# A change to a kernel

A Trainium2 kernel in raw Bass. Each change is traced through the code before it is run; then its result is given, and at the end why.

## The inputs

From the reference program:

~~~python
kernel_name = 'mk_lm_tower_d4_tok_ids512_r4_7ccc0a'
~~~

The reference program's inputs, by name, type and shape:

~~~text
x: int32 [8, 512]
L0_tok_conv_w: float32 [128, 8000, 3]
L0_attn_W_q: float32 [128, 128]
L0_attn_W_k: float32 [128, 128]
L0_attn_W_v: float32 [512, 128]
L0_attn_W_out: float32 [128, 512]
L0_ffn_gfc1_w: float32 [128, 128]
L0_ffn_gfc1_b: float32 [128]
L0_ffn_gfc2_w: float32 [8, 128]
L0_ffn_gfc2_b: float32 [8]
L0_ffn_W1: float32 [512, 128]
L0_ffn_b1: float32 [512]
L0_ffn_W2: float32 [128, 512]
L0_ffn_b2: float32 [128]
L0_ffn_ln_g: float32 [128]
L0_ffn_ln_b: float32 [128]
L0_ffn_tv_W1: float32 [8, 512, 128]
L0_ffn_tv_b1: float32 [8, 512]
L0_ffn_tv_W2: float32 [8, 128, 512]
L0_ffn_tv_b2: float32 [8, 128]
L0_ffn_tv_ln_g: float32 [8, 128]
L0_ffn_tv_ln_b: float32 [8, 128]
L1_attn_W_Q: float32 [128, 128]
L1_attn_W_K: float32 [128, 128]
L1_attn_W_V: float32 [128, 128]
L1_attn_W_G: float32 [128, 128]
L1_attn_W_O: float32 [128, 128]
L1_attn_gn_weight: float32 [128]
L1_attn_gn_bias: float32 [128]
L1_ffn_gate_weight: float32 [1, 128, 8]
L1_ffn_experts: float32 [8, 128, 128]
L2_attn_Wx: float32 [128, 64]
L2_attn_Wt: float32 [128, 64]
L2_attn_bt: float32 [64]
L2_attn_Wa: float32 [64, 1]
L2_attn_ba: float32 [1]
L2_ffn_router_w: float32 [8, 128]
L2_ffn_w_gate: float32 [8, 128, 256]
L2_ffn_w_up: float32 [8, 128, 256]
L2_ffn_w_down: float32 [8, 256, 128]
L3_attn_W: float32 [384, 128]
L3_attn_b: float32 [384]
L3_ffn_gate_w: float32 [64, 128]
L3_ffn_w1: float32 [64, 128, 64]
L3_ffn_w3: float32 [64, 128, 64]
L3_ffn_w2: float32 [64, 64, 128]
L3_ffn_sw1: float32 [128, 128]
L3_ffn_sw3: float32 [128, 128]
L3_ffn_sw2: float32 [128, 128]
~~~

## The kernel

This version passes the check below. Parts that the changes do not touch are left out, as marked.

~~~python
import numpy as np
import concourse.bass as bass
from concourse import mybir
from contextlib import ExitStack
F32 = mybir.dt.float32
I32 = mybir.dt.int32
U32 = mybir.dt.uint32
ALU = mybir.AluOpType
ACT = mybir.ActivationFunctionType
AX = mybir.AxisListType
P = 128
B, T, D = 8, 512, 128
NC_ = T // P
NT = B * NC_
# ... lines 15 to 18 left out
PAIRS = B // 2
# ... lines 20 to 29 left out
    def sb(self, name, shape, dtype=F32):
        return self.enter_context(self.nc.sbuf_tensor(name, shape, dtype))
# ... lines 32 to 36 left out
    def __init__(self, ctx, nc, name, per=0):
        self.sem = ctx.semaphore(name)
# ... lines 39 to 41 left out
def shape_constants():
# ... lines 43 to 48 left out
    out = {
# ... lines 50 to 57 left out
        "ones": np.ones((P, T)),
# ... lines 59 to 64 left out
class Memory:
    def __init__(self, ctx, nc, dram):
        self.ctx, self.nc, self.dram = ctx, nc, dram
        self.h_more = self.sb("h", [P, NT + 2 * NC_, D])
        self.h = self.h_more[:, 0:NT, :]
        self.bank = [ctx.enter_context(nc.psum_tensor(f"bank{n}", [P, T], F32)) for n in range(8)]
# ... lines 71 to 73 left out
    def sb(self, name, shape, dtype=F32):
        return self.ctx.enter_context(self.nc.sbuf_tensor(name, shape, dtype))
# ... lines 76 to 79 left out
    def load(self, layer, name):
        src = self.dram[name]
        self.load_log.append(name)
        t = layer.enter_context(self.nc.sbuf_tensor(f"w_{name}_{len(self.load_log)}", list(src.shape), src.dtype))
        s = layer.semaphore(f"loaded_{name}_{len(self.load_log)}")
# ... lines 85 to 90 left out
    def __init__(self, ctx, nc, m, tag, slots=(0, 1), tiles=NC_):
# ... lines 92 to 134 left out
def conv_attention_and_modulated_ffn(ctx, nc, m):
    S = range(2)
    w = m.w
    sig = lambda name, per=0: Signal(ctx, nc, "la_" + name, per)
# ... lines 139 to 146 left out
    ids = m.sb("ids", [P, NT], I32)
# ... lines 148 to 150 left out
    rows = m.big[:, 0:NT * TAPS * D].rearrange("p (n k) -> p n k", n=NT)
# ... lines 152 to 194 left out
    sig = lambda name, per=0: Signal(ctx, nc, "mf_" + name, per)
# ... lines 196 to 208 left out
    with nc.Block() as block:
        @block.sync
        def _(sp):
            for _, t, s, src in loads + rest + late:
# ... lines 213 to 216 left out
            for _, t, s, src in gate_loads:
# ... lines 218 to 221 left out
            for _, t, s, src in ahead:
# ... lines 223 to 226 left out
            for _, t, s, src in beside:
                sp.dma_start(t, src).then_inc(s, 16)
        @block.gpsimd
        def _(pool):
            pool.dma_start(ids[:, :], m.dram["ids"]).then_inc(ids_in.sem, 16)
            pool.wait_ge(ids_in.sem, 16)
            for n in range(NT):
# ... lines 234 to 255 left out
        def _(dve):
# ... lines 257 to 275 left out
            def totals(i):
                for s in S:
                    dve.wait_ge(k_phi.sem, k_phi.at(i, s + 1))
                    nc.vector.tensor_tensor_scan(EX[s][:, 0, :], w["ones"][:, :], KT(i, s), 0.0, ALU.mult, ALU.add).then_inc(z_sb.sem, 1)
# ... lines 280 to 358 left out
            def inputs(i):
# ... lines 360 to 374 left out
                for s in S:
                    nc.vector.tensor_scalar(gb2[s][:, :], w["ones"][:, 0:P], grow[:, 2 * i + s:2 * i + s + 1], w["gate_row"][:, 1:2],
# ... lines 377 to 403 left out
            for n in ("ones", "causal", "pair_mask", "parity"):
# ... lines 405 to 473 left out
        def _(act):
# ... lines 475 to 557 left out
        def _(pe):
# ... lines 559 to 744 left out
            for name, _, s, _ in loads:
# ... lines 746 to 830 left out
def retention_and_balanced_experts(ctx, nc, m):
    S = range(2)
    sig = lambda name, per: Signal(ctx, nc, "re_" + name, per)
# ... lines 834 to 878 left out
    sig = lambda name, per=0: Signal(ctx, nc, "be_" + name, per)
# ... lines 880 to 888 left out
    sig = lambda name, per=0: Signal(ctx, nc, "ap_" + name, per)
    axt_ps, axt_sb, kq_ps, kq_sb = sig("xt_ps"), sig("xt_sb"), sig("kq_ps"), sig("kq_sb")
    AB = m.bank[2:4]
    o = NT * (D + 1)
# ... lines 893 to 895 left out
    with nc.Block() as block:
        @block.sync
        def _(sp):
            for _, t, sem, src in late + ahead:
                sp.dma_start(t[:, :], src).then_inc(sem, 16)
        @block.gpsimd
        def _(pool):
# ... lines 903 to 927 left out
        def _(dve):
# ... lines 929 to 998 left out
            def selected(h):
# ... lines 1000 to 1005 left out
                link(nc.vector.tensor_tensor_scan(PRE[0:HE, :], w["ones"][0:HE, :], EQ[0:HE, :], 0.0, ALU.mult, ALU.add))
# ... lines 1007 to 1090 left out
            def some(count):
                for _ in range(count):
# ... lines 1093 to 1119 left out
        def _(act):
# ... lines 1121 to 1191 left out
        def _(pe):
# ... lines 1193 to 1308 left out
            def columns(h, k):
# ... lines 1310 to 1314 left out
                nc.tensor.matmul(OB[0][:, 0:NC_ * HE], w["ones"][:, 0:P], G8[h][:, :], start=True, stop=True).then_inc(col_ps.sem, 1)
# ... lines 1316 to 1413 left out
    def __init__(self, ctx, nc, m, tag, rows, E, per=1):
# ... lines 1415 to 1440 left out
def attention_and_experts(ctx, nc, m):
# ... lines 1442 to 1451 left out
    sig = lambda name, per: Signal(ctx, nc, "aa_" + name, per)
    XA = m.big[:, 0:NT * (D + 1)].rearrange("p (n d) -> p n d", d=D + 1)
    o = NT * (D + 1)
# ... lines 1455 to 1476 left out
    sig = lambda name, per: Signal(ctx, nc, "rf_" + name, per)
# ... lines 1478 to 1505 left out
    COUNT = PAIRS * NC_
    norm_c = Norm(ctx, nc, m, "bp", slots=(2, 3))
    sig = lambda name: Signal(ctx, nc, "bp_" + name, 2)
# ... lines 1509 to 1518 left out
    with nc.Block() as block:
        @block.sync
        def _(sp):
            for _, t, sem, src in late + ahead:
# ... lines 1523 to 1532 left out
        def _(pool):
# ... lines 1534 to 1536 left out
            for n in range(COUNT):
                if n == COUNT - 1:
# ... lines 1539 to 1541 left out
        def _(dve):
# ... lines 1543 to 1565 left out
            def chunk_front(step):
                if step == C_STATS:
                    dve.wait_ge(h_sb.sem, h_sb.at(COUNT - NC_, E))
# ... lines 1569 to 1572 left out
                for l in range(B):
                    if step == C_PRODUCTS[l]:
                        if l == 0:
                            dve.wait_ge(bq_sb.sem, 2)
                            dve.wait_ge(bk_sb.sem, 2)
                            dve.wait_ge(used.sem, used.at(COUNT - 1, CS))
# ... lines 1579 to 1581 left out
            def route(j, tile, step):
                logits, e2_at, shares = (LAST_LOGITS, LAST_E2, LAST_SHARES) if j == COUNT - 1 else (LOGITS, E2, SHARES)
# ... lines 1584 to 1659 left out
            for n in range(COUNT):
# ... lines 1661 to 1668 left out
            iteration(COUNT, None, tile_of(COUNT - 1), attention=False)
            for step in range(CS):
                units(COUNT - 1, CS + step)
                chunk_front(CS + step)
            dve.wait_ge(h_sb.sem, h_sb.at(COUNT - 1, E))
        @block.scalar
        def _(act):
# ... lines 1676 to 1678 left out
            def route(j, parity, step):
# ... lines 1680 to 1682 left out
                if step == (LAST_EXP if j == COUNT - 1 else EXP):
# ... lines 1684 to 1744 left out
            for n in range(COUNT):
                iteration(n, n // NC_, n % NC_)
            iteration(COUNT, None, 0, attention=False)
            for step in range(CS):
                units(COUNT - 1, CS + step)
        @block.tensor
        def _(pe):
# ... lines 1752 to 1857 left out
            for n in range(COUNT):
# ... lines 1859 to 1864 left out
            iteration(COUNT, (PAIRS - 1) * 2 * NC_, 0, attention=False)
            for step in range(CS):
                units(COUNT - 1, (COUNT - 1) % 2, CS + step)
def batch_attention(ctx, nc, m):
    S = range(2)
    sig = lambda name, per: Signal(ctx, nc, "ba_" + name, per)
# ... lines 1871 to 1903 left out
    with nc.Block() as block:
        @block.sync
        def _(sp):
            for _, t, s, src in ahead:
                sp.dma_start(t[:, :], src).then_inc(s, 16)
        @block.gpsimd
        def _(pool):
# ... lines 1911 to 1914 left out
        def _(dve):
# ... lines 1916 to 1967 left out
        def _(act):
# ... lines 1969 to 2000 left out
        def _(pe):
# ... lines 2002 to 2015 left out
                for s in S:
                    nc.tensor.matmul(KP[s][:, :], w["b_w"][:, D:2 * D], XT[s][:, :], start=True, stop=True).then_inc(k_ps.sem, 1)
                values(c)
            def values(c):
                for s in S:
                    if c:
                        pe.wait_ge(q_sb.sem, q_sb.at(c - 1, s + 1))
                    for k in range(NC_):
                        nc.tensor.matmul(VP[s][:, k * P:(k + 1) * P], (XT[s] if c else XC[s])[:, k * P:(k + 1) * P], w["b_w"][:, 2 * D:3 * D],
                                         start=k == 0, stop=False, skip_group_check=True)
                    last = nc.tensor.matmul(VP[s][:, :].rearrange("p (l d) -> p l d", d=D), w["first_row"][:, :],
                                            w["b_b"][:, :].rearrange("p (o d) -> p o d", o=1).broadcast_to([P, NC_, D]), start=False, stop=True,
                                            skip_group_check=True)
                    last.then_inc(v_ps.sem, 1)
            for c in range(NC_):
                for half in S:
                    if c:
                        pe.wait_ge(qk.sem, made(c, 4 * half + 4))
                    if c and half == 0:
                        pe.wait_ge(sh_sb.sem, sh_sb.at(c - 1, 1))
                    for b in S:
                        o = 24 - 16 * half - 8 * b
                        for g in range(4):
                            last = nc.tensor.matmul(SP[32 * g:32 * g + 32, :], w["head_win"][:, o:o + 32],
                                                    QK[4 * half + g].rearrange("p (a b t) -> p a b t", b=2, t=P)[:, :, b, :],
                                                    start=half == 0 and b == 0, stop=half == 1 and b == 1)
                    last.then_inc(sc_ps.sem, 1)
                pe.wait_ge(sh_sb.sem, sh_sb.at(c, 1))
                if c:
                    pe.wait_ge(st.sem, st.at(c - 1, 2))
                for a in range(4):
                    last = nc.tensor.transpose(SPT[:, :].rearrange("p (l a y) -> p a l y", l=L, a=4)[:, a, :, :], SH[:, a * P:(a + 1) * P], w["ident"][:, :])
                last.then_inc(sct_ps.sem, 1)
                if c == 0:
                    values(0)
                if c + 1 < NC_:
                    project(c + 1)
                for half in S:
                    pe.wait_ge(pv.sem, pv.at(c, 4 * half + 4))
                    if c:
                        pe.wait_ge(h_sb.sem, h_sb.at(c - 1, half + 1))
                    every = m.big[:, 4 * half * L * D:4 * (half + 1) * L * D].rearrange("p (l m d) -> p l m d", l=4, m=L)
                    for k in range(L):
                        last = nc.tensor.matmul(OUT[half][:, :].rearrange("p (l d) -> p l d", d=D), w["ident"][:, :], every[:, :, k, :],
                                                start=k == 0, stop=k == L - 1)
                    last.then_inc(sum_ps.sem, 1)
            for s in S:
                pe.wait_ge(norm_m.ready.sem, s + 1)
                for k in range(NC_):
                    last = nc.tensor.transpose(TURN[s][:, k * P:(k + 1) * P], MX[s][:, k, :], w["ident"][:, :])
                last.then_inc(mt_ps.sem, 1)
def capacity_mixture(ctx, nc, m):
    S = range(2)
    w = m.w
    named = lambda tag: lambda name, per=0: Signal(ctx, nc, tag + name, per)
    w13 = ctx.sb("w13", [P, CE, 2 * CH])
    w13_in, w2_in = ctx.semaphore("loaded_w13"), ctx.semaphore("loaded_w2")
    w2 = m.big[:, NT * D:NT * D + CE // 2 * 2 * D].rearrange("p (q n) -> p q n", n=2 * D)
    place_of = ctx.sb("place", [P, PAIRS, 4 * NC_])
    share = ctx.sb("share", [P, PAIRS, 4 * NC_])
    idx = ctx.sb("cc_idx", [P, PAIRS, 4 * NC_], I32)
    late = [(n, *m.load(ctx, n)) for n in ("iota", "earlier", "spare", "sw1", "sw3", "sw2")]
    sig = named("cr_")
    R8 = 2 * NC_
    R9 = R8 + 1
    XNA = m.big[:, 0:NT * D].rearrange("p (n d) -> p n d", d=D)
    GX = [m.XT, m.t512a]
    area = [m.KM[s][:, :, :].rearrange("p a t -> p (a t)") for s in S]
    ne = lambda v: v.rearrange("p (n e) -> p n e", e=CE)
    en = lambda v: v.rearrange("p (e n) -> p e n", n=R9)
    SC = [area[0][:, p * T:(p + 1) * T] for p in S]
    OH = [ne(area[0][:, (2 + k) * T:(3 + k) * T]) for k in S]
    M, INCL, KEEP = (area[1][:, n * CE * R9:(n + 1) * CE * R9] for n in range(3))
    v8 = ctx.sb("cr_v8", [P, R8, 8])
    i8 = ctx.sb("cr_i8", [P, R8, 8], U32)
    ids, pos, val, slot, alt, part_of = (ctx.sb("cr_" + n, [P, 2, R8]) for n in ("ids", "pos", "val", "slot", "alt", "part"))
    sidx = ctx.sb("cr_sidx", [P, PAIRS, 2 * R8], I32)
    vsum = ctx.sb("cr_vsum", [P, R8])
    norms = [Norm(ctx, nc, m, f"cr{p}", slots=(2 * p, 2 * p + 1)) for p in S]
    B_STEPS, C_STEPS = 8, 12
# ... lines 2096 to 2101 stand in the diff
    tiles = lambda i, s: XNA[:, (2 * i + s) * NC_:(2 * i + s + 1) * NC_, :]
    sig = named("cs_")
    SG = [m.t512b[s][:, :] for s in S]
    SHARED_G = lambda i, s: (TB(i, 0), LG(i))[s]
    SHARED_U = lambda i, s: (TB(i, 1), COUNT(i))[s]
    SHARED_Y = SHARED_G
    sg_ps, su_ps, sg_sb, s1_sb, s2_sb, sy_ps, sh_sb = (sig(n, 2) for n in ("g_ps", "u_ps", "g_sb", "s1_sb", "s2_sb", "y_ps", "h_sb"))
    sig = named("ce_")
    UN, SLOTS, DEEP, ROOM = CE // 2, 8, 4, 2
    QC = CAP // P
    X = lambda u: m.KM[0][:, u % SLOTS, :]
    Y = lambda u: m.KM[1][:, u % SLOTS, :]
    XT = lambda u: m.XT[u % 2]
    TH = lambda u: m.t512a[u % 2][:, u // 2 % 2 * CAP:(u // 2 % 2 + 1) * CAP]
    AA = lambda u: m.t512b[u % 2][:, u // 2 % 2 * CAP:(u // 2 % 2 + 1) * CAP]
    x_in = [sig(f"x_in{u}", 16) for u in range(SLOTS)]
    y_out = [sig(f"y_out{u}", 16) for u in range(SLOTS)]
    x_free, xt_ps, xt_sb, gu_ps, th_sb, a_sb = (sig(n) for n in ("x_free", "xt_ps", "xt_sb", "gu_ps", "th_sb", "a_sb"))
    aa_sb, y_ps, y_sb = (sig(n) for n in ("aa_sb", "y_ps", "y_sb"))
    XP = lambda u: m.bank[u % 2]
    GU = lambda u: m.bank[2 + u % DEEP]
    YP = lambda u: m.bank[6 + u % 2]
    acf = lambda v: v.rearrange("p (a c f) -> p a c f", a=2, c=QC)
    rows = lambda t, u: t[u * 2 * CAP:(u + 1) * 2 * CAP, :].rearrange("(a p c) d -> p a (c d)", a=2, c=QC)
    nd = lambda v: v.rearrange("p (a n) -> p a n", a=2)
    sig = named("cc_")
    BACK = [m.KM[b // 2 % 2][:, 4 * (b % 2):4 * (b % 2) + 2, :].rearrange("p k (c d) -> p k c d", c=NC_) for b in range(4)]
    got = [[sig(f"got{b}_{k}") for k in range(2)] for b in range(B)]
    summed, first, stored = sig("summed"), sig("first"), sig("stored")
    with nc.Block() as block:
        @block.sync
        def _(sp):
            for _, t, sem, src in late:
                sp.dma_start(t[:, :], src).then_inc(sem, 16)
            sp.dma_start(w13[:, :, :].rearrange("p e n -> p (e n)"), m.dram["w13"]).then_inc(w13_in, 16)
            sp.dma_start(w2.rearrange("p q n -> p (q n)"), m.dram["w2_pairs"]).then_inc(w2_in, 16)
            sp.wait_ge(scattered.sem, 16 * 2 * NT)
            for u in range(UN):
                if u >= SLOTS:
                    sp.wait_ge(x_free.sem, u - SLOTS + 1)
                sp.dma_start(nd(X(u)), rows(m.queues, u)).then_inc(x_in[u % SLOTS].sem, 16)
            for b in range(B):
                sp.wait_ge(summed.sem, b + 1)
                sp.dma_start(m.out[b, :, :].rearrange("(c p) d -> p c d", p=P), m.h[:, b * NC_:(b + 1) * NC_, :]).then_inc(stored.sem, 16)
            sp.wait_ge(stored.sem, 16 * B)
        @block.gpsimd
        def _(pool):
            def scatter(i):
                if i:
                    pool.wait_ge(norms[i % 2].ready.sem, norms[i % 2].ready.at(nth(i), 2))
                pool.wait_ge(idx_sb.sem, i + 1)
                for s in S:
# ... lines 2154 to 2159 stand in the diff
                                out=m.queues, out_offset=bass.IndirectOffsetOnAxis(ap=sidx[:, i, q:q + 1].bitcast(U32), axis=0),
                                in_=tiles(i, s)[:, c, :], in_offset=None).then_inc(scattered.sem, 16)
            root = lambda i: norms[i % 2].gpsimd(pool, nth(i))
            nc.gpsimd.memset(KEEP, 1.0).then_inc(keep_in.sem, 1)
            pool.wait_ge(keep_in.sem, 1)
            nc.gpsimd.memset(en(KEEP)[:, :, 0:1], 0.0).then_inc(keep_in.sem, 1)
            root(1)
            pool.wait_ge(m.queues_zero, 16)
            root(2)
            for i in range(PAIRS):
                scatter(i)
            for u in range(UN):
                pool.wait_ge(y_sb.sem, u + 1)
                pool.dma_start(rows(m.results, u), nd(Y(u))).then_inc(y_out[u % SLOTS].sem, 16)
            for u in range(SLOTS):
                pool.wait_ge(y_out[u].sem, 16 * UN // SLOTS)
            pool.wait_ge(kept.sem, 2 * PAIRS)
            for b in range(B):
                if b >= 4:
                    pool.wait_ge(summed.sem, b - 3)
                for k in range(2):
                    for c in range(NC_):
                        q = k * R8 + b % 2 * NC_ + c
                        pool.indirect_dma_start(
                            out=BACK[b % 4][:, k, c, :], out_offset=None, in_=m.results,
                            in_offset=bass.IndirectOffsetOnAxis(ap=idx[:, b // 2, q:q + 1].bitcast(U32), axis=0)).then_inc(got[b][k].sem, 16)
        @block.vector
        def _(dve):
            def stats(i):
                norms[i % 2].vector_stats(dve, nth(i), norms[i % 2].pair(i))
                norms[i % 2].vector_aggr(dve, nth(i))
            def scale(i):
                norms[i % 2].vector_scale(dve, nth(i), norms[i % 2].pair(i), [tiles(i, s) for s in S])
            def choose(i):
                n = [0]
                def link(ins):
                    n[0] += 1
                    ins.then_inc(bst.sem, 1)
                    dve.wait_ge(bst.sem, bst.at(i, n[0]))
                sc = ne(SC[i % 2])
                over = lambda v: v.rearrange("p (n o) -> p n o", o=1).broadcast_to([P, R8, CE])
                iota = w["iota"][:, :].rearrange("p (o e) -> p o e", o=1).broadcast_to([P, R8, CE])
                dve.wait_ge(sc_sb.sem, i + 1)
                for t in range(R8):
                    last = nc.vector.max(v8[:, t, :], sc[:, t, :])
                link(last)
                for t in range(R8):
                    last = nc.vector.max_index(i8[:, t, :], v8[:, t, :], sc[:, t, :])
                link(last)
                link(nc.vector.tensor_copy(ids[:, :, :].rearrange("p k n -> p n k"), i8[:, :, 0:2]))
                for k in range(2):
                    last = nc.vector.tensor_tensor(OH[k], iota, over(ids[:, k, :]), ALU.is_equal)
                link(last)
                if i:
                    link(nc.vector.tensor_copy(en(M)[:, :, 0], en(INCL)[:, :, R8]))
                else:
                    link(nc.vector.memset(en(M)[:, :, 0], 0.0))
                link(nc.vector.tensor_tensor(en(M)[:, :, 1:R9].rearrange("p e n -> p n e"), OH[0], OH[1], ALU.add))
                nc.vector.tensor_tensor_scan(INCL, KEEP, M, 0.0, ALU.mult, ALU.add).then_inc(cu_sb.sem, 1)
                link(nc.vector.tensor_tensor(vsum[:, :], v8[:, :, 0], v8[:, :, 1], ALU.add))
                link(nc.vector.tensor_scalar(vsum[:, :], vsum[:, :], 1e-20, None, ALU.add))
                assert n[0] == B_STEPS
            def place(i):
                n = [0]
                def link(ins):
                    n[0] += 1
                    ins.then_inc(cst.sem, 1)
                    dve.wait_ge(cst.sem, cst.at(i, n[0]))
                kn = lambda v: v.rearrange("p o (k n) -> p (o k) n", k=2)
                spare = w["spare"][:, i * 2 * R8:(i + 1) * 2 * R8].rearrange("p (k n) -> p k n", k=2)
                dve.wait_ge(pos_ps.sem, i + 1)
                count = ne(COUNT(i)[:, :])
                for k in range(2):
                    link(nc.vector.tensor_tensor(OH[k], OH[k], count, ALU.mult))
                for k in range(2):
                    link(nc.vector.tensor_reduce(pos[:, k, :], OH[k], AX.X, ALU.add))
                link(nc.vector.scalar_tensor_tensor(slot[:, :, :], ids[:, :, :], float(CAP), pos[:, :, :], ALU.mult, ALU.add))
                link(nc.vector.tensor_scalar(val[:, :, :], pos[:, :, :], float(CAP), None, ALU.is_lt))
                link(nc.vector.tensor_tensor(alt[:, :, :], slot[:, :, :], spare, ALU.subtract))
                link(nc.vector.tensor_tensor(alt[:, :, :], alt[:, :, :], val[:, :, :], ALU.mult))
# ... lines 2240 to 2310 left out
            last_part(UN - 1)
            dve.wait_ge(sh_sb.sem, sh_sb.at(PAIRS - 1, 2))
            for b in range(B):
                routed_sum(b)
        @block.scalar
        def _(act):
            def scores(i):
                for s in S if i else ():
                    act.wait_ge(gx_ps.sem, gx_ps.at(i - 1, s + 1))
                    if i >= 2:
                        act.wait_ge(su_ps.sem, su_ps.at(i - 2, s + 1))
                    nc.scalar.copy(GX[i % 2][s][:, :], TB(i, s)[:, :]).then_inc(gx_sb.sem, 1)
                act.wait_ge(lg_ps.sem, i + 1)
                if i >= 2:
                    act.wait_ge(cu_sb.sem, i - 1)
                nc.scalar.activation(SC[i % 2], LG(i)[:, :], ACT.Sigmoid).then_inc(sc_sb.sem, 1)
            def shared_gate(i):
                for s in S:
                    act.wait_ge(sg_ps.sem, sg_ps.at(i, s + 1))
                    if i:
                        act.wait_ge(sy_ps.sem, sy_ps.at(i - 1, s + 1))
                    nc.scalar.activation(SG[s], SHARED_G(i, s)[:, :], ACT.Sigmoid).then_inc(sg_sb.sem, 1)
            scores(0)
            scores(1)
            for i in range(PAIRS):
                shared_gate(i)
                if i + 2 < PAIRS:
                    scores(i + 2)
            act.wait_ge(su_ps.sem, su_ps.at(PAIRS - 1, 2))
            for u in range(UN + 1):
                if u < UN:
                    act.wait_ge(xt_ps.sem, u + 1)
                    if u >= ROOM:
                        act.wait_ge(gu_ps.sem, u - ROOM + 1)
                    nc.scalar.copy(XT(u)[:, :], XP(u)[:, :]).then_inc(xt_sb.sem, 1)
                if u >= 1:
                    v = u - 1
                    act.wait_ge(gu_ps.sem, v + 1)
                    if v >= DEEP:
                        act.wait_ge(aa_sb.sem, v - DEEP + 1)
                    nc.scalar.activation(TH(v), GU(v)[:, 0:CAP], ACT.Tanh, scale=0.5).then_inc(th_sb.sem, 1)
        @block.tensor
        def _(pe):
            def gate(i):
                for s in S if i else ():
                    pe.wait_ge(norms[i % 2].ready.sem, norms[i % 2].ready.at(nth(i), s + 1))
                    if i >= 2:
                        pe.wait_ge(sh_sb.sem, sh_sb.at(i - 2, 2))
                    for c in range(NC_):
                        last = nc.tensor.transpose(TB(i, s)[:, c * P:(c + 1) * P], tiles(i, s)[:, c, :], w["ident"][:, :])
                    last.then_inc(gx_ps.sem, 1)
                for s in S:
                    if i:
                        pe.wait_ge(gx_sb.sem, gx_sb.at(i - 1, s + 1))
                    for c in range(NC_):
                        n = s * NC_ + c
                        last = nc.tensor.matmul(LG(i)[:, n * CE:(n + 1) * CE], GX[i % 2][s][:, c * P:(c + 1) * P], w["c_gate"][:, :], start=True, stop=True)
                last.then_inc(lg_ps.sem, 1)
            def count(i):
                pe.wait_ge(cu_sb.sem, i + 1)
                if i >= 2:
                    pe.wait_ge(s2_sb.sem, s2_sb.at(i - 2, 2))
                into = ne(COUNT(i)[:, :])
                nc.tensor.matmul(into, w["earlier"][:, :], en(M)[:, :, 1:R9].rearrange("p e n -> p n e"), start=True, stop=False)
                nc.tensor.matmul(into, w["ones"][:, 0:P], en(INCL)[:, :, 0:R8].rearrange("p e n -> p n e"), start=False, stop=True).then_inc(pos_ps.sem, 1)
            def shared_hidden(i):
                for s in S:
                    if s == 0:
                        if i:
                            pe.wait_ge(gx_sb.sem, gx_sb.at(i - 1, 2))
                    else:
                        pe.wait_ge(sc_sb.sem, i + 1)
                    nc.tensor.matmul(SHARED_G(i, s)[:, :], w["sw1"][:, :], GX[i % 2][s][:, :], start=True, stop=True).then_inc(sg_ps.sem, 1)
                for s in S:
                    if s == 1:
                        pe.wait_ge(cst.sem, cst.at(i, 2))
                    nc.tensor.matmul(SHARED_U(i, s)[:, :], w["sw3"][:, :], GX[i % 2][s][:, :], start=True, stop=True).then_inc(su_ps.sem, 1)
            def shared_out(i):
                for s in S:
                    pe.wait_ge(s2_sb.sem, s2_sb.at(i, s + 1))
# ... lines 2391 to 2399 stand in the diff
                pe.wait_ge(m.loaded[name], 16)
            shared_hidden(0)
            shared_out(0)
            gate(2)
            count(1)
            for i in range(1, PAIRS - 1):
                shared_hidden(i)
                count(i + 1)
                shared_out(i)
                if i + 2 < PAIRS:
                    gate(i + 2)
            shared_hidden(PAIRS - 1)
            shared_out(PAIRS - 1)
# ... lines 2413 to 2418 stand in the diff
                    if u >= ROOM:
                        pe.wait_ge(xt_sb.sem, u - ROOM + 1)
                    for n in range(2 * QC):
                        last = nc.tensor.transpose(XP(u)[:, n * P:(n + 1) * P], X(u)[:, n * P:(n + 1) * P], w["ident"][:, :])
                    last.then_inc(xt_ps.sem, 1)
                if 1 <= u <= UN:
                    v = u - 1
                    pe.wait_ge(xt_sb.sem, v + 1)
                    if v >= DEEP:
                        pe.wait_ge(aa_sb.sem, v - DEEP + 1)
                    for k in range(2):
                        for a in range(2):
                            last = nc.tensor.matmul(GU(v)[a * CH:(a + 1) * CH, k * CAP:(k + 1) * CAP], w13[:, 2 * v + a, k * CH:(k + 1) * CH],
                                                    XT(v)[:, a * CAP:(a + 1) * CAP], start=True, stop=True)
                            if k == a == 0:
                                last.then_inc(x_free.sem, 1)
                    last.then_inc(gu_ps.sem, 1)
                if u >= 3:
                    v = u - 3
                    pe.wait_ge(aa_sb.sem, v + 1)
                    if v >= ROOM:
                        pe.wait_ge(y_sb.sem, v - ROOM + 1)
                    for c in range(QC):
                        last = nc.tensor.matmul(YP(v)[:, c * 2 * D:(c + 1) * 2 * D], AA(v)[:, c * P:(c + 1) * P], w2[:, v, :], start=True, stop=True)
                    last.then_inc(y_ps.sem, 1)
def workspace(m):
    m.big = m.sb("big", [P, 12288 + 0])
    m.nstat = [m.sb(f"nstat{s}", [P, NC_, 6]) for s in range(4)]
    m.nmv = [m.sb(f"nmv{s}", [P, NC_, 2]) for s in range(4)]
    m.nrstd = [m.sb(f"nrstd{s}", [P, NC_]) for s in range(4)]
    m.fence = m.sb("fence", [P, 4])
    m.pool_fence = m.sb("pool_fence", [P, 2])
    m.minus_half = m.sb("minus_half", [P, 64])
    m.XN = [m.sb(f"XN{s}", [P, NC_, D]) for s in range(2)]
    m.XT = [m.sb(f"XT{s}", [P, T]) for s in range(2)]
    m.t512a = [m.sb(f"t512a{s}", [P, T]) for s in range(2)]
    m.t512b = [m.sb(f"t512b{s}", [P, T]) for s in range(2)]
    m.t512c = [m.sb(f"t512c{s}", [P, 2, T]) for s in range(2)]
    m.KM = [m.sb(f"KM{s}", [P, NH, T]) for s in range(2)]
    m.A = [m.big[:, s * 4 * T:(s + 1) * 4 * T].rearrange("p (a c t) -> p a c t", a=4, c=NC_) for s in range(2)]
    o = 8 * T
    m.V = [m.big[:, o + s * 4 * T:o + (s + 1) * 4 * T].rearrange("p (c n) -> p c n", c=NC_) for s in range(2)]
    o = 16 * T
    m.OT = [m.big[:, o + s * 4 * T:o + (s + 1) * 4 * T].rearrange("p (g n) -> p g n", g=NC_) for s in range(2)]
    m.XNA = m.big[:, 0:8 * T].rearrange("p (n d) -> p n d", d=D)
    m.XTA = m.big[:, 8 * T:16 * T]
    m.KTOK = [m.sb(f"KTOK{s}", [P, 3, D]) for s in range(2)]
    m.ST = [m.sb(f"ST{s}", [P, 3, T]) for s in range(2)]
def build(nc, dram, out, upto=None):
    whole = Layer(nc)
    with whole:
        m = Memory(whole, nc, dram)
        workspace(m)
        m.out = out
        m.queues = nc.dram_tensor("queues", (CE * CAP + 2 * NT * P, D), F32).ap()
        m.results = nc.dram_tensor("results", (CE * CAP, D), F32).ap()
        m.zeros = m.sb("zeros", [P, T])
        m.queues_zero = whole.semaphore("queues_zero")
        m.early = ["ones", "causal", "same_head", "head_col", "wq", "wk", "wv", "wout"]
        with nc.Block() as block:
            @block.gpsimd
            def _(pool):
                nc.gpsimd.memset(m.minus_half[:, :], -0.5)
                nc.gpsimd.memset(m.zeros[:, :], 0.0)
                nc.gpsimd.memset(m.h_more[:, NT:NT + 2 * NC_, :], 0.0)
        for layer in LAYERS[:upto]:
            own = Layer(nc)
            layer(own, nc, m)
            own.end()
        if upto is not None:
            stored = whole.semaphore("stored")
            with nc.Block() as block:
                @block.sync
                def _(sp):
                    sp.dma_start(out.rearrange("b (c p) d -> p (b c) d", p=P), m.h[:, :, :]).then_inc(stored, 16)
                    sp.wait_ge(stored, 16)
LAYERS = [conv_attention_and_modulated_ffn, retention_and_balanced_experts, attention_and_experts,
          batch_attention, capacity_mixture]
def laid_out(inputs):
    a = {k: np.asarray(v) for k, v in inputs.items()}
    row = lambda x: np.ascontiguousarray(x)
    out = dict(shape_constants())
    out["ids"] = row(a["x"].reshape(NT, P).T)
# ... lines 2502 to 2561 left out
    out["spare"] = row((CE * CAP + np.arange(2 * NT)[None, :] * P + p[:, None]).astype(np.float32))
# ... lines 2563 to 2583 left out
~~~

## The check

Each version is built for the chip and then run in the instruction-level simulator with its race detector on. The run must end, and the outputs must be finite and agree with the reference within bounds. A version can fail by a data race, a semaphore race, a deadlock, NaN or inf, wrong values, a read of memory that it has not written, or a refusal by the build. The simulator fills memory that was never written with NaN and refuses most reads of bytes that still belong to an earlier tile.

## Change 1, to the kernel above

~~~diff
--- before.py
+++ after.py
@@ -2096,6 +2096,7 @@
     gx_ps, gx_sb, lg_ps, sc_sb = sig("xt_ps", 2), sig("xt_sb", 2), sig("lg_ps", 1), sig("sc_sb", 1)
     bst, cst, cu_sb, pos_ps, idx_sb, kept = sig("bst", B_STEPS), sig("cst", C_STEPS), sig("cu_sb", 1), sig("pos_ps", 1), sig("idx_sb", 1), sig("kept", 1)
     scattered, keep_in = sig("scattered", 0), sig("keep_in", 0)
+    near_end, mark = sig("near_end", 0), ctx.sb("cr_mark", [P, 1])
     nth = lambda i: i // 2 - (i % 2 == 0)
     TB = lambda i, s: m.bank[2 * (i % 2) + s]
     LG, COUNT = (lambda i: m.bank[4 + i % 2]), (lambda i: m.bank[6 + i % 2])
@@ -2154,6 +2155,8 @@
                     for c in range(NC_):
                         if i == 0 and s == 0 and c == NC_ - 1:
                             root(3)
+                        if i == PAIRS - 1 and s == 1 and c == NC_ - 2:
+                            nc.gpsimd.memset(mark[:, :], 0.0).then_inc(near_end.sem, 1)
                         for k in range(2):
                             q = k * R8 + s * NC_ + c
                             pool.indirect_dma_start(
@@ -2391,9 +2394,13 @@
                     for c in range(NC_):
                         last = nc.tensor.matmul(SHARED_Y(i, s)[:, c * P:(c + 1) * P], SG[s][:, c * P:(c + 1) * P], w["sw2"][:, :], start=True, stop=True)
                     last.then_inc(sy_ps.sem, 1)
+            def warm(bank, count):
+                for _ in range(count):
+                    nc.tensor.matmul(bank[:, :], w["ones"][:, 0:P], w["ones"][:, :], start=True, stop=True)
             pe.wait_ge(m.loaded["c_gate"], 16)
             gate(0)
             pe.wait_ge(m.loaded["earlier"], 16)
+            warm(COUNT(0), 12)
             count(0)
             gate(1)
             for name in ("sw1", "sw3", "sw2"):
@@ -2413,6 +2420,8 @@
             pe.wait_ge(sh_sb.sem, sh_sb.at(PAIRS - 1, 2))
             pe.wait_ge(w13_in, 16)
             pe.wait_ge(w2_in, 16)
+            pe.wait_ge(near_end.sem, 1)
+            warm(m.bank[7], 14)
             for u in range(UN + 3):
                 if u < UN:
                     pe.wait_ge(x_in[u % SLOTS].sem, 16 * (u // SLOTS + 1))
~~~

### Trace

1. The hunks in order.
 - Setup adds the semaphore `near_end` and the SBUF tensor `cr_mark`, [P, 1] F32.
 - Pool's `scatter` gains one memset of `mark`, with +1 on `near_end`.
 - PE gains `warm`, and `warm(COUNT(0), 12)` before `count(0)`, which writes PSUM bank 6 and reads `w["ones"]`.
 - PE gains `pe.wait_ge(near_end.sem, 1)` and `warm(m.bank[7], 14)` before the expert loop.

2. Names and space. `sig` is still `named("cr_")` at the insertion, so the semaphore is `cr_near_end`; it clashes with no printed name. `cr_mark` is new too. `sig("near_end", 0)` has the form of `sig("scattered", 0)`, and `.sem` is the field used. The tensor adds 4 bytes per partition before any padding; the SBUF total cannot be formed because many weights are left out. One semaphore is added, and the printed ones of this layer number roughly a hundred, against the 256 per core in the Trainium skill's overview, of which some are reserved.

3. Does the memset run exactly once? T = 512 gives `NC_` = 4, B = 8 gives `PAIRS` = 4. For i = 0, 1, 2 the test `i == PAIRS - 1` is false. At i = 3, s = 1, c = 2 it holds once, outside the k loop. `near_end` goes 0 to 1, and the single wait asks for 1. It is a compute increment by one engine, so no other increment can meet that wait. `mark` is never read and no other line writes it. The indirect DMAs around it read `tiles` and `sidx` and write `m.queues`, which are different bytes, and `scattered` still receives 2 * 32 increments of 16.

4. Can PE's wait on `near_end` close a cycle? Pool reaches the memset after `norms[1].ready` and `idx_sb` at 4, plus earlier scatters. `idx_sb` follows DVE's `place(3)`, whose PE input is `pos_ps` at 4. PE issues `count(3)` in the loop at i = 2, long before the new wait. `shared_hidden(3)` waits `cst.at(3, 2)`, so `place(3)` has already begun by then, and PE has also passed `sh_sb.at(3, 2)`. The printed part of `place` waits on PE only at its start; its tail, with the `idx_sb` increment, is left out. Pool's own waits on `y_sb` and `kept` come after all scatters. No printed line makes the memset depend on anything PE issues after the new wait.

5. Are the `warm` operands legal? The stationary operand is `w["ones"][:, 0:P]`, 128 by 128; the moving operand is `w["ones"][:, :]`, 128 by 512, as `np.ones((P, T))`. The output is [P, T] F32, 2 KiB, one bank, within the 512-column limit of the Trainium skill's PSUM page. `ones` is in `m.early`, and earlier layers read it by the same name, in scans and matmuls. The parameter `count` hides the function only inside `warm`; `count(0)` still calls the function.

6. `warm(COUNT(0), 12)` runs before the `cu_sb` wait of `count(0)`. Who could touch bank 6 then? In this block `gate(0)` skips its transposes and writes bank 4; `scores(0)` reads bank 4; `choose(0)` works in SBUF. DVE's first printed read of bank 6 is in `place(0)`, after `dve.wait_ge(pos_ps.sem, i + 1)`, and `pos_ps` comes from the later `count(0)`. The earlier layer lies in an earlier `nc.Block`. Some DVE lines are left out, but the printed lines show no reader that early.

7. Does the warm data survive in the counts? `into = ne(COUNT(i)[:, :])` spans all 512 columns, and its first matmul has `start=True`, so bits clear and every column is overwritten. The second, `start=False`, accumulates. The warm sums of 128 disappear. Matmuls start and complete in program order on TensorE, by the Trainium skill's TensorE page, so `pos_ps` covers the twelve unsignalled matmuls.

8. `warm(m.bank[7], 14)`: bank 7 is `COUNT(3)` and `SHARED_U(3, 1)`. The count is read by `place(3)`; PE waited `cst.at(3, 2)` before overwriting it. The shared product is read before `s2_sb.at(3, 2)`, which `shared_out(3)` awaits, and `sh_sb.at(PAIRS - 1, 2)` stands just before. No reader remains.

9. The next users of bank 7 are `YP(1)`, `YP(3)`, and so on. `YP(1)` is written at u = 4 with `start=True`, on the same in-order PE, in 128-row matmuls like the warm ones. Its two 256-column pieces cover the bank, given `CAP` = 256, which the `k * CAP` columns of `GU` suggest. Consumers wait `y_ps`, after that write. At u = 0 PE transposes into bank 0, untouched by the warm.

10. Nothing found fails. The riskiest access is the early write of bank 6, ahead of the `cu_sb` wait; it is closed by `dve.wait_ge(pos_ps.sem, i + 1)` together with the `start=True` of `count(0)`. What remains open is only in left-out lines. The forecast is that the version passes, with the added matmuls changing timing but no values.

Verdict before the run: it passes the check (chance of passing: 93 in 100).

### Result

The version passed the check.

## Why change 1 passed

A near version failed with a semaphore race:

~~~text
SemaphoreRace: PE (I-19590) waits for semaphore $160 cr_scattered >= 960, which can be met by Pool (I-17960) (incremented it to 16), Pool (I-17963) (incremented it to 32), Pool (I-17966) (incremented it to 48), Pool (I-17969) (incremented it to 64), Pool (I-17972) (incremented it to 80), Pool (I-17975) (incremented it to 96), Pool (I-17982) (incremented it to 112), Pool (I-17985) (incremented it to 128), Pool (I-17988) (incremented it to 144), Pool (I-17991) (incremented it to 160), Pool (I-17994) (incremented it to 176), Pool (I-17997) (incremented it to 192), Pool (I-18000) (incremented it to 208), Pool (I-18003) (incremented it to 224), Pool (I-18006) (incremented it to 240), Pool (I-1800 [cut]
~~~

From that version to this one:

~~~diff
--- before.py
+++ after.py
@@ -2097,4 +2097,5 @@
     bst, cst, cu_sb, pos_ps, idx_sb, kept = sig("bst", B_STEPS), sig("cst", C_STEPS), sig("cu_sb", 1), sig("pos_ps", 1), sig("idx_sb", 1), sig("kept", 1)
     scattered, keep_in = sig("scattered", 0), sig("keep_in", 0)
+    near_end, mark = sig("near_end", 0), ctx.sb("cr_mark", [P, 1])
     nth = lambda i: i // 2 - (i % 2 == 0)
     TB = lambda i, s: m.bank[2 * (i % 2) + s]
@@ -2155,4 +2156,6 @@
                         if i == 0 and s == 0 and c == NC_ - 1:
                             root(3)
+                        if i == PAIRS - 1 and s == 1 and c == NC_ - 2:
+                            nc.gpsimd.memset(mark[:, :], 0.0).then_inc(near_end.sem, 1)
                         for k in range(2):
                             q = k * R8 + s * NC_ + c
@@ -2418,5 +2421,5 @@
             pe.wait_ge(w13_in, 16)
             pe.wait_ge(w2_in, 16)
-            pe.wait_ge(scattered.sem, 16 * (2 * NT - 4))
+            pe.wait_ge(near_end.sem, 1)
             warm(m.bank[7], 14)
             for u in range(UN + 3):
~~~

The easiest place to break is PE's new wait before `warm(m.bank[7], 14)`. It must delay PE until Pool is nearly done scattering, without resting on an ambiguous count.

The near version used `pe.wait_ge(scattered.sem, 16 * (2 * NT - 4))`. With NT = 32 that is 960 of a final 1024, so 60 of 64 indirect DMAs sharing one semaphore. The message says PE's wait for `cr_scattered >= 960` can be met by many different Pool DMAs. The rule comes from the message. The Trainium skill's DMA page gives the ground: engines finish independently, so when DMAs in flight share a semaphore, an intermediate count does not tell which bytes landed.

This version instead waits for `near_end` at 1. Its one increment comes from one memset, executed once at i = 3, s = 1, c = 2, just before the last 4 scatters are issued. The full wait `sp.wait_ge(scattered.sem, 16 * 2 * NT)` remains, and it needs every increment.

The marker does not show that any scatter has landed, and `warm` needs none: it reads only `w["ones"]` and writes bank 7. That bank's earlier users are behind `sh_sb.at(PAIRS - 1, 2)`, and `YP(1)` later overwrites it with `start=True`. `warm(COUNT(0), 12)` is likewise overwritten by `count(0)`, before `pos_ps` lets DVE read.

The trace in hindsight. The forecast was right. Step 3 decided it: one memset, one increment, a wait for 1; steps 6 to 9 clear the two warmed banks. Step 2 is false in "roughly a hundred": the printed semaphores of this layer come to 72, made of 32 in `x_in`, `y_out` and `got`, 32 other named signals including `near_end`, 2 for `w13` and `w2`, and 6 from `m.load`; those inside `Norm` are left out. Step 8 rests on left-out lines for the reads before `s2_sb`, and step 9 guesses `CAP` = 256. Step 4 left the tail of `place` open; the pass settles that no deadlock occurs, and that the space and semaphores sufficed for the build. A run on the chip: not run.

To carry over. When an engine must start near the end of a stream of DMAs that share a semaphore, check whether it waits for a partial count or for a separate single increment; the latter marks issue only, so check also that the work behind it needs none of the DMAs' data.
